# A change to a kernel

A Trainium2 kernel in raw Bass. Each change is traced through the code before it is run; then its result is given, and at the end why.

## The inputs

The reference program's inputs, by name, type and shape:

~~~text
x: float32 [4, 256, 256]
ctx_1024: float32 [4, 256, 128]
g_xattn: float32 [1]
g_ffn: float32 [1]
L0_xattn_in_proj_w: float32 [256, 128]
L0_xattn_conv_w: float32 [256, 4]
L0_xattn_conv_b: float32 [256]
L0_xattn_x_proj_w: float32 [40, 256]
L0_xattn_dt_proj_w: float32 [256, 8]
L0_xattn_dt_proj_b: float32 [256]
L0_xattn_A_log: float32 [256, 16]
L0_xattn_D: float32 [256]
L0_ffn_w_gate: float32 [1024, 256]
L0_ffn_w_up: float32 [1024, 256]
L0_ffn_w_down: float32 [256, 1024]
~~~

## The kernel

This version passes the check below. Parts that the changes do not touch are left out, as marked.

~~~python
import math
from contextlib import ExitStack
import concourse.bass as bass
from concourse import mybir
F32 = mybir.dt.float32
BF16 = mybir.dt.bfloat16
ALU = mybir.AluOpType
ACT = mybir.ActivationFunctionType
AX = mybir.AxisListType
P = 128
B, L, E = 4, 256, 256
DM, DS, DR, DC = 128, 16, 8, 4
I = 1024
HALF = E // P
LC = L // P
NI = I // P
# ... lines 17 to 26 left out
FOLDS = NI.bit_length() - 1
DT0 = 96
class Chain:
    def __init__(self, sem, per_batch):
        self.sem, self.per_batch = sem, per_batch
# ... lines 32 to 34 left out
    def __call__(self, ins):
        self.count += 1
        ins.then_inc(self.sem, 1)
        self.eng.wait_ge(self.sem, self.base + self.count)
    def end(self):
        assert self.count == self.per_batch, (self.count, self.per_batch)
def gated_ssm_ffn(nc, x, ctx_1024, g_xattn, g_ffn, in_proj_w, conv_w, conv_b, x_proj_w, dt_proj_w, dt_proj_b,
                  A_log, D, w_gate, w_up, w_down, ident, hadamard, out):
    stack = ExitStack()
    with stack:
        def sb(name, shape, dt=F32):
            return stack.enter_context(nc.sbuf_tensor(name, shape, dt))
        def sem(name):
            return stack.enter_context(nc.semaphore(name))
# ... lines 49 to 126 left out
        hT = sb("hT", [P, LC, NI, P])
# ... lines 128 to 135 left out
        am2 = sb("am2", [P, LC])
        sc2 = sb("sc2", [P, LC])
        dq2 = sb("dq2", [P, LC])
        tq = ctxs[:].rearrange("p b c d -> p (b c d)")
        q2 = wq[:, 2].rearrange("p (t n) -> p t n", t=LC)
        q2T = sb("q2T", [P, LC, NI, P], BF16)
        ot = sb("ot", [P, LC, E])
        BC, GP, UP = (stack.enter_context(nc.psum_tensor(n, [P, 2 * 512], F32)) for n in ("BC", "GP", "UP"))
        PB, PC = BC[:, 0:512], BC[:, 512:1024]
        PY = stack.enter_context(nc.psum_tensor("PY", [P, 512], F32))
        yg = PY[:].rearrange("p (c e) -> p c e", c=LC)
        X = stack.enter_context(nc.psum_tensor("X", [P, 512], F32))[:]
        bank4, bank5 = GP[:, 0:512], GP[:, 512:1024]
        bank6, bank7 = UP[:, 0:512], UP[:, 512:1024]
        mean1, ve1, nt1 = (UP[:, 8 * i:8 * (i + 1)] for i in range(3))
        wgT = wT[:, 0].rearrange("p (h i) -> p h i", h=HALF)
        wuT = wT[:, 1].rearrange("p (h i) -> p h i", h=HALF)
        wdT = wT[:, 2].rearrange("p (a o) -> p a o", a=NI)
        ld_consts, ld_ctx0, ld_inw, ld_taps, ld_small, ld_ctx, ld_x, ld_had, ld_gate = (
            sem(n) for n in ("ld_consts", "ld_ctx0", "ld_inw", "ld_taps", "ld_small", "ld_ctx", "ld_x", "ld_had",
                             "ld_gate"))
        ld_cb, ld_conv, ld_w = sem("ld_cb"), sem("ld_conv"), [sem(f"ld_w{i}") for i in range(3)]
        zeroed, consts, decay_zeroed = sem("zeroed"), sem("consts"), sem("decay_zeroed")
        pe_setup, act_setup, dve_setup = sem("pe_setup"), sem("act_setup"), sem("dve_setup")
        act_gate, dve_aneg, dve_consts = sem("act_gate"), sem("dve_aneg"), sem("dve_consts")
        dve_stat1, act_r1, dve_r1 = sem("dve_stat1"), sem("act_r1"), sem("dve_r1")
        wabs_done, pe_wsum, dve_winv, pool_wt, dve_wq, pe_wT, dve_wT = (
            sem(n) for n in ("wabs_done", "pe_wsum", "dve_winv", "pool_wt", "dve_wq", "pe_wT", "dve_wT"))
        act_tap, dve_conv, dve_drive = sem("act_tap"), sem("dve_conv"), sem("dve_drive")
        dve_fold = sem("dve_fold")
        pe_B, act_B, act_decay, pool_drive, dve_scan, pe_C, dve_prod, pe_acc = (
            sem(n) for n in ("pe_B", "act_B", "act_decay", "pool_drive", "dve_scan", "pe_C", "dve_prod", "pe_acc"))
        pe_xin, dve_inwk, act_conv, act_u, pe_xdbl, pool_split, act_dtlo, pe_draw = (
            sem(n) for n in ("pe_xin", "dve_inwk", "act_conv", "act_u", "pe_xdbl", "pool_split", "act_dtlo", "pe_draw"))
        act_spread, act_sp, delta_ready, du_ready, act_sz, pe_szT, act_szT, pe_y, dve_x2 = (
            sem(n) for n in ("act_spread", "act_sp", "delta_ready", "du_ready", "act_sz", "pe_szT", "act_szT",
                             "pe_y", "dve_x2"))
        dve_yg = sem("dve_yg")
        pe_drive, pe_BT, act_BT, pe_duT, act_duT = (
# ... lines 175 to 186 stand in the diff
        dve_once = sem("dve_once")
        act_r2_link = Chain(sem("act_r2_link"), 1)
        act_sp_link = Chain(sem("act_sp_link"), 1)
        pool_stage = sem("pool_stage")
        pool_split_link = Chain(sem("pool_split_link"), 2)
        pool_gs, dve_dq = sem("pool_gs"), sem("dve_dq")
        dve_ln_link = Chain(sem("dve_ln_link"), 2)
        pool_ln_link = Chain(sem("pool_ln_link"), 3)
        dve_sc_link = Chain(sem("dve_sc_link"), 2)
        dve_amax = sem("dve_amax")
        act_raw = sem("act_raw")
        low_set = sem("low_set")
        block = stack.enter_context(nc.Block())
        def front_bank(n):
            return bank4 if n < 2 else X
        def BT_part(n):
            return (X if n == 0 else front_bank(n))[:, L:L + LC * DS]
        def duT_bank(n):
            return bank4 if n == 1 else X
        def dt_bank(n):
            return bank5 if n < 2 else X
        def gateT_bank(k):
            return bank6 if k == 0 else X
        def tokens_bank(f):
            return bank6 if f == 0 else X
        def drive_bank(h):
            return (PB, bank7)[h]
        def ffn_bank(f, t):
            return (GP, UP)[t] if f == B - 1 else GP
        def transform_bank(f, t):
            if f < B - 2:
                return GP
            return BC if (f, t) in ((B - 2, 1), (B - 1, 0)) else UP
        def q2_bank(f, t):
            if f < B - 2:
                return bank6
            return X if (f, t) == (B - 1, 1) else PY[:]
        def drives_before(m):
            return m - DVE_DRIVES
        def du_of(n, eng, ops):
            if n >= 2:
                eng.wait_ge(pe_duT, n - 1)
            eng.wait_ge(delta_ready, n + 1)
            ops.tensor_tensor(du[:, n % 2], delta[:, n % 2], u[:, n % 3], ALU.mult).then_inc(du_ready, 1)
        def softplus_tail(n, eng, ops, link, part):
            if part == 0:
                link.begin(eng, n - 1)
                eng.wait_ge(act_sp, n + 1)
                link(ops.tensor_scalar(spm[:], spe[:], 1.0, 1.0, ALU.mult, ALU.add))
                link(ops.tensor_scalar(spm[:], spm[:], 1.0, -1.0, ALU.mult, ALU.add))
                link(ops.tensor_tensor(spm[:], spm[:], spe[:], ALU.subtract))
            if part == 1:
                if n >= 2:
                    eng.wait_ge(act_decay, STEPS * (n - 1))
                link(ops.tensor_tensor(spl[:], spl[:], spm[:], ALU.subtract))
                ops.tensor_tensor(delta[:, n % 2], spl[:], spr[:], ALU.add).then_inc(delta_ready, 1)
            if part == 2:
                du_of(n, eng, ops)
                link.end()
        @block.sync
        def _(sp):
            cr = tiles(ctx_1024)
            sp.dma_start(ctxs[:, 0], cr[:, 0:LC]).then_inc(ld_ctx0, 16)
            sp.dma_start(inw[:], in_proj_w.rearrange("(h p) d -> p h d", p=P)).then_inc(ld_inw, 16)
            with nc.allow_non_contiguous_dma(reason="one value per partition"):
                sp.dma_start(cb[:], conv_b.rearrange("(h p) -> p h", p=P)).then_inc(ld_cb, 16)
            sp.dma_start(xpw[:], x_proj_w).then_inc(ld_small, 16)
            sp.wait_ge(zeroed, 1)
            sp.dma_start(dtw[:, :, DT0:DT0 + DR], dt_proj_w.rearrange("(h p) r -> p h r", p=P)).then_inc(ld_small, 16)
            with nc.allow_non_contiguous_dma(reason="one value per partition"):
                for dst, src in ((dtb, dt_proj_b), (dskip, D)):
                    sp.dma_start(dst[:], src.rearrange("(h p) -> p h", p=P)).then_inc(ld_conv, 16)
            sp.dma_start(ctxs[:, 1:B].rearrange("p b c d -> p (b c) d"), cr[:, LC:B * LC]).then_inc(ld_ctx, 16)
            sp.dma_start(wnat[:, 0].rearrange("p (a h) -> p a h", a=NI),
                         w_gate.rearrange("(a p) h -> p a h", p=P)).then_inc(ld_w[0], 16)
            sp.dma_start(xs[:].rearrange("p b c d -> p (b c) d"), tiles(x)).then_inc(ld_x, 16)
            sp.dma_start(wnat[:, 1].rearrange("p (a h) -> p a h", a=NI),
                         w_up.rearrange("(a p) h -> p a h", p=P)).then_inc(ld_w[1], 16)
# ... lines 265 to 274 stand in the diff
        def _(pe):
            def setup():
                pe.wait_ge(ld_consts, 16)
                pe.wait_ge(ld_ctx0, 16)
                for c in range(LC):
                    last = nc.tensor.transpose(bank4[:, P * c:P * (c + 1)], ctxs[:, 0, c], id32[:])
                last.then_inc(pe_setup, 1)
                pe.wait_ge(ld_inw, 16)
                for h in range(HALF):
                    last = nc.tensor.transpose(bank5[:, P * h:P * (h + 1)], inw[:, h], id32[:])
                last.then_inc(pe_setup, 1)
            def setup_x_dbl():
                pe.wait_ge(ld_small, 16 * 2)
                for h in range(HALF):
                    last = nc.tensor.transpose(PY[:, P * h:P * h + DR + 2 * DS], xpw[:, P * h:P * (h + 1)],
                                               id32[0:DR + 2 * DS, 0:DR + 2 * DS])
                last.then_inc(pe_setup, 1)
            def setup_dt():
                pe.wait_ge(ld_small, 16 * 2)
                for h in range(HALF):
                    last = nc.tensor.transpose(PB[0:DT0 + DR, P * h:P * (h + 1)], dtw[:, h], id32[:])
                last.then_inc(pe_setup, 1)
            def setup_in_proj():
                pe.wait_ge(dve_inwk, 2)
                for k in range(DC):
                    for h in range(HALF):
                        last = nc.tensor.transpose(UP[:, E * k + P * h:E * k + P * (h + 1)], inwk[:, k, h], id32[:])
                last.then_inc(pe_setup, 1)
            def first_in_proj():
                pe.wait_ge(dve_setup, 2)
                for h in range(HALF):
                    last = nc.tensor.matmul(bank4[:, L * h:L * (h + 1)], inw0T[:, P * h:P * (h + 1)], ctxT[:, 0, :],
                                            start=True, stop=True)
                last.then_inc(pe_xin, 1)
            def setup_late():
                pe.wait_ge(ld_ctx, 16)
                pe.wait_ge(act_setup, 1)
                for b in range(1, B):
                    for c in range(LC):
                        at = (b - 1) * L + P * c
# ... lines 315 to 328 left out
            def drive_rows(m, h):
# ... lines 330 to 332 left out
                elif h == 0:
# ... lines 334 to 351 left out
            def du_T(n):
# ... lines 353 to 355 left out
                elif n == 1:
# ... lines 357 to 359 left out
                elif n == 2:
                    pe.wait_ge(act_conv, 2)
                else:
                    pe.wait_ge(act_qT, 2)
# ... lines 364 to 404 left out
            def in_proj(n, h):
                if h > 0:
                    pass
                elif n == 1:
# ... lines 409 to 412 left out
                elif n == 2:
# ... lines 414 to 436 left out
            def dt_proj(n):
# ... lines 438 to 440 left out
                elif n == 1:
# ... lines 442 to 450 left out
            def gate_T(k):
# ... lines 452 to 454 left out
                elif k + 1 < B:
                    pe.wait_ge(act_spread, k + 2)
                else:
                    pe.wait_ge(act_duT, B)
                    pe.wait_ge(act_qT, k - 1)
# ... lines 460 to 464 left out
            def tokens_T(f):
                pe.wait_ge(rounded, f + 1)
                if f == 0:
                    pe.wait_ge(dve_wT, 6)
                elif f + 1 < B:
                    pe.wait_ge(act_szT, f + 2)
                else:
                    pe.wait_ge(act_szT, B)
                    pe.wait_ge(act_qT, B - 1)
# ... lines 474 to 477 left out
                last.then_inc(pe_qT, 1)
            def gate(f, t):
                if f < B - 1:
                    pe.wait_ge(act_qT, f + 1)
                else:
                    pe.wait_ge(dve_qT, 1)
# ... lines 484 to 486 left out
                elif f < B - 1 and t == 0:
                    pe.wait_ge(act_tq, LC * f)
                elif f < B - 1:
                    pe.wait_ge(act_sg, LC * f + 1)
                elif t == 0:
# ... lines 492 to 494 left out
                tokens_by(f, t, wgT, pe_gate)
            def up(f, t):
                if f == B - 1:
                    pe.wait_ge(act_sg, LC * f + t + 1)
                elif t == 0:
                    pe.wait_ge(act_sg, LC * f + 2)
                else:
                    pe.wait_ge(dve_mul, LC * f + 1)
                tokens_by(f, t, wuT, pe_up)
            def tokens_by(f, t, w, done):
                for i in range(2):
                    for h in range(HALF):
                        last = nc.tensor.matmul(ffn_bank(f, t)[:, 512 * i:512 * (i + 1)], qT[:, h, P * t:P * (t + 1)],
                                                w[:, h, 512 * i:512 * (i + 1)],
                                                start=(h == 0), stop=(h == HALF - 1))
                last.then_inc(done, 1)
            def inter_T(f, t):
                if f < B - 1:
                    pe.wait_ge(pool_fold, LC * f + t + 1)
                else:
                    pe.wait_ge(dve_fold, FOLDS * (t + 1))
                if t == 1:
                    pe.wait_ge(act_tp, LC * f + 1)
                    if f < B - 2:
                        pe.wait_ge(act_tq, LC * f + 1)
                elif f < B - 1:
                    pe.wait_ge(dve_mul, LC * f + 2)
                for a in range(NI):
                    last = nc.tensor.transpose(GP[:, P * a:P * (a + 1)], fold[:, t, P * a:P * (a + 1)], id32[:])
                last.then_inc(pe_tp, 1)
            def hadamard_mm(f, t):
                pe.wait_ge(act_tp, LC * f + t + 1)
                if f == t == 0:
                    pe.wait_ge(ld_had, 16)
                if f == B - 2:
                    pe.wait_ge(dve_scan, HALF * B * STEPS)
                    if t == 0:
                        pe.wait_ge(dve_out, LC * (B - 2))
                    else:
                        pe.wait_ge(dve_prod, B * STEPS)
                elif (f, t) == (B - 1, 0):
                    pe.wait_ge(act_tq, LC * f)
                elif f == B - 1:
                    pe.wait_ge(dve_mul, LC * f + 2)
                dst = transform_bank(f, t)
                for a in range(NI):
                    last = nc.tensor.matmul(dst[:, P * a:P * (a + 1)], hT[:, t, a, :], had[:], start=True, stop=True)
# ... lines 542 to 553 stand in the diff
                else:
                    pe.wait_ge(dve_qT, 1)
                for a in range(NI):
                    last = nc.tensor.transpose(q2_bank(f, t).bitcast(BF16)[:, P * a:P * (a + 1)],
                                               q2[:, t, P * a:P * (a + 1)], id16[:])
# ... lines 559 to 565 stand in the diff
                    last = nc.tensor.matmul(q2_bank(f, t)[:, 0:E], q2T[:, t, a, :], wdT[:, a, :],
                                            start=(a == 0), stop=(a == NI - 1))
                last.then_inc(pe_dn, 1)
            def weight_sum():
                pe.wait_ge(wabs_done, 3)
                pe.wait_ge(act_szT, 1)
                nc.tensor.matmul(bank6[:, 0:3], onesf[:], wsum[:], start=True, stop=True).then_inc(pe_wsum, 1)
            def weight_T(i):
                m, part = divmod(i, 2)
                pe.wait_ge(dve_wq, m + 1)
                if i == 0:
                    pe.wait_ge(dve_winv, 1)
                if i >= 2:
                    pe.wait_ge(dve_wT, i - 1)
                if i == 1:
                    pe.wait_ge(act_spread, 2)
                bk = (bank6 if i % 2 == 0 else bank5).bitcast(BF16)
                for k in range(8):
                    if m < 2:
                        blk = wq[:, m].rearrange("p (a h c) -> p h a c", a=NI, h=HALF)[:, part, k, :]
                    else:
                        a, oh = 4 * part + k // 2, k % 2
                        blk = wq[:, m].rearrange("p (o a c) -> p o a c", o=HALF, a=NI)[:, oh, a, :]
                    last = nc.tensor.transpose(bk[:, P * k:P * (k + 1)], blk, id16[:])
                last.then_inc(pe_wT, 1)
            setup()
            first_in_proj()
            setup_x_dbl()
            setup_dt()
            setup_in_proj()
            setup_late()
            x_dbl(0)
            dt_proj(0)
            first_B_T()
            B_rows(0)
            in_proj(1, 0)
            du_T(0)
            B_rows(1)
            C_rows(0)
# ... lines 605 to 675 left out
            drive_rows(14, 0)
            drive_rows(14, 1)
            C_rows(13)
            gate(0, 1)
            drive_rows(15, 0)
            drive_rows(15, 1)
            up(0, 0)
            C_rows(14)
            up(0, 1)
            drive_rows(16, 0)
            drive_rows(16, 1)
            accumulate(12)
            C_rows(15)
            drive_rows(17, 0)
            accumulate(13)
            drive_rows(17, 1)
            accumulate(14)
            dt_proj(3)
            drive_rows(18, 0)
            C_rows(16)
            accumulate(15)
            C_rows(17)
            drive_rows(18, 1)
            accumulate(16)
            inter_T(0, 0)
            drive_rows(19, 0)
            C_rows(18)
            drive_rows(19, 1)
            drive_rows(20, 0)
            hadamard_mm(0, 0)
            drive_rows(20, 1)
            accumulate(17)
            inter_T(0, 1)
            drive_rows(21, 0)
            C_rows(19)
            gate_T(2)
            C_rows(20)
            drive_rows(21, 1)
            hadamard_mm(0, 1)
# ... lines 715 to 721 stand in the diff
            du_T(3)
            gate(1, 0)
            drive_rows(23, 0)
            drive_rows(23, 1)
            gate(1, 1)
            accumulate(20)
            drive_rows(24, 0)
            up(1, 0)
            drive_rows(24, 1)
            C_rows(22)
# ... lines 732 to 738 stand in the diff
            drive_rows(25, 1)
            accumulate(23)
            gate_T(3)
            C_rows(24)
            down(0, 1)
            drive_rows(26, 0)
            C_rows(25)
            drive_rows(26, 1)
            drive_rows(27, 0)
            inter_T(1, 0)
            hadamard_mm(1, 0)
            drive_rows(27, 1)
            C_rows(26)
            accumulate(24)
            inter_T(1, 1)
# ... lines 754 to 760 stand in the diff
            tokens_T(2)
            drive_rows(29, 0)
            gate(2, 0)
            drive_rows(29, 1)
            C_rows(28)
            gate(2, 1)
            drive_rows(30, 0)
            up(2, 0)
            drive_rows(30, 1)
            down(1, 0)
            drive_rows(31, 0)
            up(2, 1)
# ... lines 773 to 779 stand in the diff
            down(1, 1)
            C_rows(31)
            accumulate(30)
            accumulate(31)
            inter_T(2, 0)
            hadamard_mm(2, 0)
            inter_T(2, 1)
            hadamard_mm(2, 1)
            q2_T(2, 0)
            tokens_T(3)
            gate(3, 0)
            down(2, 0)
            up(3, 0)
            gate(3, 1)
            up(3, 1)
            inter_T(3, 0)
            q2_T(2, 1)
            hadamard_mm(3, 0)
            inter_T(3, 1)
            down(2, 1)
            hadamard_mm(3, 1)
            q2_T(3, 0)
            down(3, 0)
            q2_T(3, 1)
            down(3, 1)
        @block.scalar
        def _(act):
            def setup_loads():
                act.dma_start(id32[:], ident).then_inc(ld_consts, 16)
                act.dma_start(cw[:], conv_w.rearrange("(h p) k -> p h k", p=P)).then_inc(ld_taps, 16)
                act.dma_start(gates[:, 0:1], g_xattn.partition_broadcast(P)).then_inc(ld_gate, 16)
                act.dma_start(gates[:, 1:2], g_ffn.partition_broadcast(P)).then_inc(ld_gate, 16)
                act.dma_start(alog[:], A_log.rearrange("(h p) n -> p h n", p=P)).then_inc(ld_gate, 16)
            def first_tap():
                act.wait_ge(consts, 1)
                act.wait_ge(ld_taps, 16)
                act.wait_ge(ld_cb, 16)
                act.wait_ge(pe_xin, 1)
                for h in range(HALF):
# ... lines 819 to 821 left out
            def xpw_out():
                act.wait_ge(pe_setup, 3)
                xp = PY[:, 0:HALF * P].rearrange("p (h k) -> p h k", h=HALF)
                nc.scalar.copy(xpwT[:, :, 0:DT0].rearrange("p h (i k) -> p h i k", i=3),
                               xp[:, :, DR:DR + 2 * DS].unsqueeze(2).to_broadcast([P, HALF, 3, 2 * DS]))
                nc.scalar.copy(xpwT[:, :, DT0:DT0 + DR], xp[:, :, 0:DR]).then_inc(act_setup, 1)
            def dtw_out():
                act.wait_ge(pe_setup, 4)
                nc.scalar.copy(dtwT[DT0:DT0 + DR, :], PB[DT0:DT0 + DR, 0:E]).then_inc(act_setup, 1)
# ... lines 831 to 838 left out
            def inw_out():
                act.wait_ge(pe_setup, 5)
                nc.scalar.copy(inwT[:].rearrange("p k e -> p (k e)"), UP[:]).then_inc(act_setup, 1)
            def ctx_out():
                act.wait_ge(pe_setup, 6)
                nc.scalar.copy(ctxT[:, 1:3], PC.rearrange("p (b l) -> p b l", b=2))
                nc.scalar.copy(ctxT[:, 3], PY[:, 0:L]).then_inc(act_setup, 1)
# ... lines 846 to 854 left out
            def copy_B(m):
                act.wait_ge(pe_B, m + 1)
                nc.scalar.copy(Bs[:, m], PB.rearrange("p (n l) -> p n l", n=NB)).then_inc(act_B, 1)
# ... lines 858 to 870 left out
            def copy_BT(n):
# ... lines 872 to 877 left out
                nc.scalar.copy(BT[:, n % 2], BT_part(n).rearrange("p (c k) -> p c k", c=LC)).then_inc(act_BT, 1)
            def copy_duT(n):
# ... lines 880 to 882 left out
                nc.scalar.copy(duT[:, n % 2], duT_bank(n).rearrange("p (c e) -> p c e", c=LC)).then_inc(act_duT, 1)
# ... lines 884 to 889 left out
            def silu_u(n):
# ... lines 891 to 893 left out
                elif n == 1:
# ... lines 895 to 912 left out
            def high_pieces(n):
# ... lines 914 to 916 left out
                nc.scalar.copy(high[:], front_bank(n)[0:2 * 2 * DS, 0:L]).then_inc(act_high, 1)
                nc.scalar.copy(raw[:], front_bank(n)[0:2 * 2 * DS, 0:L]).then_inc(act_raw, 1)
                nc.scalar.copy(bc3[4 * DS:6 * DS, n], front_bank(n)[4 * DS:6 * DS, 0:L]).then_inc(act_high0, 1)
            def dt_rows(n):
                act.wait_ge(pe_xdbl, n + 1)
                nc.scalar.copy(dtlo[DT0:DT0 + DR, :], front_bank(n)[DT0:DT0 + DR, 0:L]).then_inc(act_dtlo, 1)
# ... lines 923 to 936 left out
                nc.scalar.activation(spl[:], spe[:], ACT.Ln, bias=one_c[:]).then_inc(act_sp, 1)
                link.end()
            def gate_out(k):
                act.wait_ge(pe_szT, k + 1)
                if k >= 1:
                    act.wait_ge(dve_x2, k)
                nc.scalar.activation(szT[:], gateT_bank(k).rearrange("p (c e) -> p c e", c=LC), ACT.Copy,
                                     scale=tg[:, 0:1]).then_inc(act_szT, 1)
            def rstd2(f):
                link = act_r2_link.begin(act, f)
                act.wait_ge(dve_stat2, f + 1)
                link(nc.scalar.activation(ln2[:], mv2[:, :, 1], ACT.Ln, bias=eps_c[:]))
                nc.scalar.activation(r2[:], ln2[:], ACT.Exp, bias=zero_c[:], scale=-0.5).then_inc(act_r2, 1)
                link.end()
            def second_norm(f):
                act.wait_ge(pool_r2, f + 1)
                for c in range(LC):
                    last = nc.scalar.activation(xn[:, c], x2[:, f % 2, c], ACT.Identity, bias=mr2[:, c:c + 1],
                                                scale=rn2[:, c:c + 1])
                last.then_inc(act_xn, 1)
            def scale_tokens(f):
                act.wait_ge(dve_ainv, f + 1)
                for c in range(LC):
                    last = nc.scalar.activation(xn[:, c], xn[:, c], ACT.Identity, bias=magic_c[:], scale=ainv[:, c:c + 1])
                last.then_inc(act_xr, 1)
            def silu_gate(f, t):
                act.wait_ge(pe_gate, LC * f + t + 1)
                act.wait_ge(pool_gs, f + 1)
                nc.scalar.activation(sg[:, t], ffn_bank(f, t)[:], ACT.Silu, bias=zero_c[:], scale=gs[:, t:t + 1]).then_inc(act_sg, 1)
            def inter_out(f, t):
                act.wait_ge(pe_tp, LC * f + t + 1)
                nc.scalar.copy(hT[:, t].rearrange("p a c -> p (a c)"), GP[:]).then_inc(act_tp, 1)
            def quant_down(f, t):
                act.wait_ge(dve_sc, LC * f + t + 1)
                if LC * f + t >= 1:
                    act.wait_ge(rounded_down, LC * f + t)
                nc.scalar.activation(tq, transform_bank(f, t)[:], ACT.Identity, bias=magic_c[:], scale=sc2[:, t:t + 1]
                                     ).then_inc(act_tq, 1)
            def tokens_out_early(f):
# ... lines 976 to 985 stand in the diff
                nc.scalar.preload_act_table_set("natural_log_exp_and_others")
            setup_loads()
            for_silu()
            first_tap()
            xpw_out()
            dtw_out()
            inw_out()
            tanh_gates()
            silu_u(0)
            ctx_out()
            for_exp()
            dt_rows(0)
            weight_abs(0)
            exp_A()
            high_pieces(0)
            softplus(0)
            copy_B(0)
            copy_BT(0)
            first_rstd()
            weight_abs(1)
            decays(0)
            decays(1)
            copy_B(1)
            for_silu()
            copy_duT(0)
            silu_z(0)
            silu_u(1)
            for_exp()
            decays(2)
            dt_rows(1)
            decays(3)
            copy_BT(1)
            high_pieces(1)
            decays(4)
            softplus(1)
            decays(5)
            weight_abs(2)
            gate_out(0)
            decays(6)
# ... lines 1025 to 1039 left out
            decays(12)
            rstd2(0)
            gate_out(1)
            decays(13)
            decays(14)
            second_norm(0)
            decays(15)
            for_silu()
            conv_out(3)
            silu_u(3)
            scale_tokens(0)
            copy_duT(2)
            dt_rows(3)
            tokens_out_early(0)
            copy_BT(3)
            high_pieces(3)
            silu_gate(0, 0)
            silu_z(2)
            silu_gate(0, 1)
            for_exp()
            decays(16)
            decays(17)
            decays(18)
            decays(19)
            decays(20)
            decays(21)
            softplus(3)
            decays(22)
            inter_out(0, 0)
            decays(23)
            rstd2(1)
            quant_down(0, 0)
            second_norm(1)
            inter_out(0, 1)
            scale_tokens(1)
            gate_out(2)
            for_silu()
            silu_z(3)
            tokens_out_early(1)
# ... lines 1079 to 1092 stand in the diff
            decays(30)
            gate_out(3)
            rstd2(2)
            quant_down(1, 0)
            inter_out(1, 1)
            second_norm(2)
            for_silu()
            scale_tokens(2)
            quant_down(1, 1)
# ... lines 1102 to 1111 stand in the diff
            inter_out(2, 1)
            second_norm(3)
            quant_down(2, 0)
            scale_tokens(3)
            silu_gate(3, 0)
            silu_gate(3, 1)
            quant_down(2, 1)
            inter_out(3, 0)
            inter_out(3, 1)
            quant_down(3, 0)
            quant_down(3, 1)
        @block.gpsimd
        def _(pool):
            def drives(m):
                b, j = divmod(m, STEPS)
                pool.wait_ge(act_BT, b + 1)
                pool.wait_ge(act_duT, b + 1)
                if m >= RING + DVE_DRIVES:
                    pool.wait_ge(pe_drive, HALF * drives_before(m - RING + 1))
                for c in range(LC):
                    for n in range(NB):
                        last = nc.gpsimd.tensor_scalar(driveT[:, m % RING, c, n], duT[:, b % 2, c],
                                                       BT[:, b % 2, c, NB * j + n:NB * j + n + 1], 1.0, ALU.mult, ALU.mult)
                last.then_inc(pool_drive, 1)
            def token_factors(f):
                pool.wait_ge(dve_amax, f + 1)
                pool.wait_ge(dve_winv, 1)
                if f >= 1:
                    pool.wait_ge(act_sg, LC * f)
                    pool.wait_ge(dve_mul, LC * f)
                for c in range(LC):
                    nc.gpsimd.tensor_scalar(gs[:, c:c + 1], amax[:, c:c + 1], wmean[:, 0:1], 1.0, ALU.mult, ALU.mult)
                for c in range(LC):
                    last = nc.gpsimd.tensor_scalar(us[:, c:c + 1], amax[:, c:c + 1], wmean[:, 1:2], 1.0, ALU.mult, ALU.mult)
                last.then_inc(pool_gs, 1)
            def round_tokens_early(f):
                pool.wait_ge(act_xr, f + 1)
# ... lines 1149 to 1154 stand in the diff
                pool.wait_ge(act_high, n + 1)
                pool.wait_ge(act_raw, n + 1)
                link(nc.gpsimd.tensor_tensor(rest[:], raw[:], high[:], ALU.subtract))
                link(nc.gpsimd.tensor_scalar(mid[:], rest[:], low_rows[:], 1.0, ALU.mult, ALU.mult))
                nc.gpsimd.tensor_tensor(bc3[0:4 * DS, n], rest[:], mid[:], ALU.subtract).then_inc(pool_split, 1)
                link.end()
            def second_rstd(f):
                link = pool_ln_link.begin(pool, f)
                pool.wait_ge(dve_stat2, f + 1)
                pool.wait_ge(act_r2, f + 1)
                cols = [slice(c, c + 1) for c in range(LC)]
                for c in range(LC):
                    ins = nc.gpsimd.tensor_scalar(ve2[:, cols[c]], mv2[:, c, 1:2], LN_EPS, r2[:, cols[c]], ALU.add, ALU.mult)
                link(ins)
                for c in cols:
                    ins = nc.gpsimd.tensor_scalar(nt2[:, c], ve2[:, c], r2[:, c], -0.5, ALU.mult, ALU.mult)
                link(ins)
                for c in cols:
                    ins = nc.gpsimd.tensor_scalar(rn2[:, c], nt2[:, c], 1.5, r2[:, c], ALU.add, ALU.mult)
                link(ins)
                for c in range(LC):
                    ins = nc.gpsimd.tensor_scalar(mr2[:, cols[c]], mv2[:, c, 0:1], rn2[:, cols[c]], -1.0, ALU.mult, ALU.mult)
                ins.then_inc(pool_r2, 1)
                link.end()
            def fold_tile(f, t, stage):
                if stage == 0:
                    pool.wait_ge(dve_mul, LC * f + t + 1)
                else:
                    pool.wait_ge(pool_stage, (FOLDS - 1) * (LC * f + t) + stage)
                src, dst = ((inter, fold), (fold, inter))[stage % 2]
                done = pool_stage if stage + 1 < FOLDS else pool_fold
                gap = NI >> (stage + 1)
                src, dst = (v[:, t].rearrange("p (g s w) -> p g s w", s=2, w=gap * P) for v in (src, dst))
                nc.gpsimd.tensor_tensor(dst[:, :, 0, :], src[:, :, 0, :], src[:, :, 1, :], ALU.add)
                nc.gpsimd.tensor_tensor(dst[:, :, 1, :], src[:, :, 0, :], src[:, :, 1, :], ALU.subtract).then_inc(done, 1)
            def weight_scale(m):
                pool.wait_ge(dve_winv, 1)
                pool.wait_ge(ld_w[m], 16)
                nc.gpsimd.tensor_scalar(wnat[:, m], wnat[:, m], winv[:, m:m + 1], MAGIC, ALU.mult, ALU.add
# ... lines 1194 to 1295 left out
        def _(dve):
# ... lines 1297 to 1389 left out
            def stats2(f, link):
# ... lines 1391 to 1397 left out
                ins.then_inc(dve_stat2, 1)
# ... lines 1399 to 1402 left out
                link(nc.vector.tensor_reduce(amax[:], xn[:], AX.X, ALU.max, apply_absolute_value=True))
                cols = [slice(c, c + 1) for c in range(LC)]
                for c in cols:
                    ins = nc.vector.tensor_scalar(amax[:, c], amax[:, c], Q_EPS, 1.0 / QB, ALU.max, ALU.mult)
                ins.then_inc(dve_amax, 1)
                dve.wait_ge(dve_amax, f + 1)
                nc.vector.reciprocal(ainv[:], amax[:]).then_inc(dve_ainv, 1)
                link.end()
            def round_tokens(f):
                dve.wait_ge(act_xr, f + 1)
                nc.vector.tensor_scalar(q[:], xn[:], MAGIC + QB - 1, MAGIC, ALU.min, ALU.subtract).then_inc(rounded, 1)
            def tokens_out(f):
                dve.wait_ge(pe_qT, f + 1)
                nc.vector.tensor_scalar(qT[:], X.bitcast(BF16)[:, 0:HALF * L].rearrange("p (h l) -> p h l", h=HALF),
                                        -QB, None, ALU.max).then_inc(dve_qT, 1)
            def gate_times_up(f, t):
                dve.wait_ge(act_sg, LC * f + t + 1)
                dve.wait_ge(pe_up, LC * f + t + 1)
                dve.wait_ge(pool_gs, f + 1)
                nc.vector.scalar_tensor_tensor(out=inter[:, t], in0=ffn_bank(f, t)[:], scalar=us[:, t:t + 1], in1=sg[:, t],
                                               op0=ALU.mult, op1=ALU.mult).then_inc(dve_mul, 1)
            def fold_last(t):
                dve.wait_ge(dve_mul, LC * (B - 1) + t + 1)
                for i in range(FOLDS):
                    src, dst = ((inter, fold), (fold, inter))[i % 2]
                    gap = NI >> (i + 1)
                    src, dst = (v[:, t].rearrange("p (g s w) -> p g s w", s=2, w=gap * P) for v in (src, dst))
                    nc.vector.tensor_tensor(dst[:, :, 0, :], src[:, :, 0, :], src[:, :, 1, :], ALU.add)
                    nc.vector.tensor_tensor(dst[:, :, 1, :], src[:, :, 0, :], src[:, :, 1, :], ALU.subtract).then_inc(dve_fold, 1)
                    if i + 1 < FOLDS:
                        dve.wait_ge(dve_fold, FOLDS * t + i + 1)
            def absmax2(f, t):
                link = dve_sc_link.begin(dve, LC * f + t)
                dve.wait_ge(pe_h, LC * f + t + 1)
                a = am2[:, t:t + 1]
                link(nc.vector.tensor_reduce(a, transform_bank(f, t)[:], AX.X, ALU.max, apply_absolute_value=True))
                link(nc.vector.tensor_scalar(a, a, Q_EPS, 1.0 / QB, ALU.max, ALU.mult))
                nc.vector.reciprocal(sc2[:, t:t + 1], a).then_inc(dve_sc, 1)
                nc.vector.tensor_scalar(dq2[:, t:t + 1], a, wdn[:], None, ALU.mult).then_inc(dve_dq, 1)
# ... lines 1442 to 1450 stand in the diff
                dve.wait_ge(pe_dn, LC * f + t + 1)
                dve.wait_ge(dve_dq, LC * f + t + 1)
                if f >= 1:
                    dve.wait_ge(stored[t], 16 * f)
                nc.vector.scalar_tensor_tensor(out=ot[:, t], in0=q2_bank(f, t)[:, 0:E], scalar=dq2[:, t:t + 1],
                                               in1=x2[:, f % 2, t], op0=ALU.mult, op1=ALU.add).then_inc(dve_out, 1)
            def weight_means():
                dve.wait_ge(pe_wsum, 1)
                dve.wait_ge(act_gate, 1)
                link_once(nc.vector.tensor_scalar(wmean[:], bank6[:, 0:3], 1.0 / (2 * P * I), Q_EPS, ALU.mult, ALU.max))
                nc.vector.tensor_tensor(wdn[:], wmean[:, 2:3], tg[:, 1:2], ALU.mult)
                nc.vector.reciprocal(winv[:], wmean[:]).then_inc(dve_winv, 1)
            def weight_round(m):
                dve.wait_ge(pool_wt, m + 1)
                nc.vector.tensor_scalar(wq[:, m], wnat[:, m], MAGIC + 1.0, MAGIC, ALU.min, ALU.subtract).then_inc(dve_wq, 1)
            def weight_out(i):
                dve.wait_ge(pe_wT, i + 1)
                nc.vector.tensor_scalar(wT[:].rearrange("p m n -> p (m n)")[:, I * i:I * (i + 1)],
                                        (bank6 if i % 2 == 0 else bank5).bitcast(BF16), -1.0, None, ALU.max
                                        ).then_inc(dve_wT, 1)
            def first_norm():
                dve.wait_ge(ld_x, 16)
                for i in range(B * LC):
                    last = nc.vector.bn_stats(st1[:, i], xs[:, i // LC, i % LC])
                link_once(last)
                for i in range(B * LC):
                    last = nc.vector.bn_aggr(mv1[:, i], st1[:, i])
                last.then_inc(dve_stat1, 1)
                dve.wait_ge(dve_stat1, 1)
                dve.wait_ge(act_setup, 3)
                nc.vector.tensor_copy(mean1, mv1[:, :, 0])
                link_once(nc.vector.tensor_scalar(ve1, mv1[:, :, 1], LN_EPS, None, ALU.add))
            pick_rows()
            first_tokens_out()
            first_inw_out()
            inw_taps()
            first_conv()
            first_norm()
            negate_A()
# ... lines 1490 to 1647 left out
def tiles(t):
    return t.rearrange("b l n -> (b l) n").rearrange("(c p) n -> p c n", p=P)
# ... lines 1650 to 1670 left out
~~~

## The check

Each version is built for the chip and then run in the instruction-level simulator with its race detector on. The run must end, and the outputs must be finite and agree with the reference within bounds. A version can fail by a data race, a semaphore race, a deadlock, NaN or inf, wrong values, a read of memory that it has not written, or a refusal by the build. The simulator fills memory that was never written with NaN and refuses most reads of bytes that still belong to an earlier tile. The race detector takes semaphore waits and drains, with what follows from them, as order. Queue order serves between TensorE's matmuls and transposes, except in the row-tile case below; on another engine it does not order a compute instruction's write after an earlier compute instruction's read, whatever the distance. It also counts as data races, when nothing orders them, two engines on one PSUM bank and 32-partition quadrant, reads included; two matmuls from different row tiles of one tiling mode into one bank and quadrant; and two Pool instructions in which different Q7 cores both read or both write the same 16 partitions, the cores being counted from each operand's start partition. A wait on an engine's compute instruction covers its earlier compute instructions. Most reads of SBUF or PSUM bytes last written under another tensor's name are refused, padding included.

## Change 1, to the kernel above

~~~diff
--- before.py
+++ after.py
@@ -175,12 +175,13 @@
             sem(n) for n in ("pe_drive", "pe_BT", "act_BT", "pe_duT", "act_duT"))
         act_high, act_high0, pool_diag = sem("act_high"), sem("act_high0"), sem("pool_diag")
         pool_r2, act_xn, dve_ainv, act_xr = (sem(n) for n in ("pool_r2", "act_xn", "dve_ainv", "act_xr"))
-        dve_stat2, act_r2, rounded, pe_qT, dve_qT, pe_gate, pe_up, act_sg, dve_mul, act_qT, act_q2T = (
+        dve_stat2, act_r2, rounded, pe_qT, dve_qT, pe_gate, pe_up, act_sg, dve_mul, act_qT = (
             sem(n) for n in ("dve_stat2", "act_r2", "rounded", "pe_qT", "dve_qT", "pe_gate", "pe_up", "act_sg", "dve_mul",
-                          "act_qT", "act_q2T"))
+                          "act_qT"))
         pool_fold, pe_tp, act_tp, pe_h, dve_sc, act_tq, rounded_down, pe_q2T, dve_q2T, pe_dn, dve_out = (
             sem(n) for n in ("pool_fold", "pe_tp", "act_tp", "pe_h", "dve_sc", "act_tq", "rounded_down", "pe_q2T", "dve_q2T",
                              "pe_dn", "dve_out"))
+        turned = [sem(f"turned_{t}") for t in range(LC)]
         stored = [sem(f"stored_{t}") for t in range(LC)]
         pool_front_link = Chain(sem("pool_front_link"), 4)
         dve_front_link = Chain(sem("dve_front_link"), 3)
@@ -265,10 +266,22 @@
             sp.dma_start(wnat[:, 2].rearrange("p (o i) -> p o i", o=HALF),
                          w_down.rearrange("(o p) i -> p o i", p=P)).then_inc(ld_w[2], 16)
             sp.dma_start(had[:], hadamard).then_inc(ld_had, 16)
-            for b in range(B):
-                for t in range(LC):
-                    sp.wait_ge(dve_out, LC * b + t + 1)
-                    sp.dma_start(tiles(out)[:, LC * b + t], ot[:, t]).then_inc(stored[t], 16)
+            def turn_down(f, t):
+                sp.wait_ge(rounded_down, LC * f + t + 1)
+                if f >= 1:
+                    sp.wait_ge(pe_dn, LC * (f - 1) + t + 1)
+                sp.dma_start(q2T[:, t], q2[:, t], transpose=True).then_inc(turned[t], 16)
+            def store(b, t):
+                sp.wait_ge(dve_out, LC * b + t + 1)
+                sp.dma_start(tiles(out)[:, LC * b + t], ot[:, t]).then_inc(stored[t], 16)
+            for f in range(B - 2):
+                turn_down(f, 0)
+                turn_down(f, 1)
+                store(f, 0)
+                store(f, 1)
+            for f in range(B - 2, B):
+                store(f, 0)
+                store(f, 1)
             for t in range(LC):
                 sp.wait_ge(stored[t], 16 * B)
         @block.tensor
@@ -542,12 +555,7 @@
                 last.then_inc(pe_h, 1)
             def q2_T(f, t):
                 pe.wait_ge(rounded_down, LC * f + t + 1)
-                if f < B - 2:
-                    if f + t > 0:
-                        pe.wait_ge(dve_out, LC * f + t)
-                    else:
-                        pe.wait_ge(act_qT, 1)
-                elif (f, t) == (B - 2, 0):
+                if (f, t) == (B - 2, 0):
                     pe.wait_ge(dve_x2, B)
                 elif (f, t) != (B - 1, 1):
                     pe.wait_ge(dve_out, LC * f + t)
@@ -559,7 +567,11 @@
                 last.then_inc(pe_q2T, 1)
             def down(f, t):
                 if f < B - 2:
-                    pe.wait_ge(act_q2T, LC * f + t + 1)
+                    pe.wait_ge(turned[t], 16 * (f + 1))
+                    if f + t > 0:
+                        pe.wait_ge(dve_out, LC * f + t)
+                    else:
+                        pe.wait_ge(act_qT, 1)
                 else:
                     pe.wait_ge(dve_q2T, LC * (f - B + 2) + t + 1)
                 for a in range(NI):
@@ -715,7 +727,6 @@
             accumulate(18)
             drive_rows(22, 0)
             drive_rows(22, 1)
-            q2_T(0, 0)
             C_rows(21)
             tokens_T(1)
             accumulate(19)
@@ -732,7 +743,6 @@
             accumulate(21)
             down(0, 0)
             accumulate(22)
-            q2_T(0, 1)
             C_rows(23)
             drive_rows(25, 0)
             up(1, 1)
@@ -754,7 +764,6 @@
             drive_rows(28, 0)
             accumulate(25)
             hadamard_mm(1, 1)
-            q2_T(1, 0)
             accumulate(26)
             C_rows(27)
             drive_rows(28, 1)
@@ -773,7 +782,6 @@
             drive_rows(31, 1)
             C_rows(29)
             accumulate(27)
-            q2_T(1, 1)
             accumulate(28)
             C_rows(30)
             accumulate(29)
@@ -976,10 +984,6 @@
                 act.wait_ge(pe_qT, f + 1)
                 nc.scalar.copy(qT[:], tokens_bank(f).bitcast(BF16)[:, 0:HALF * L].rearrange("p (h l) -> p h l", h=HALF)
                                ).then_inc(act_qT, 1)
-            def q2_out_early(f, t):
-                act.wait_ge(pe_q2T, LC * f + t + 1)
-                nc.scalar.copy(q2T[:, t], q2_bank(f, t).bitcast(BF16).rearrange("p (a c) -> p a c", a=NI)
-                               ).then_inc(act_q2T, 1)
             def for_silu():
                 nc.scalar.preload_act_table_set("silu_and_others")
             def for_exp():
@@ -1079,14 +1083,12 @@
             quant_down(0, 1)
             copy_duT(3)
             silu_gate(1, 0)
-            q2_out_early(0, 0)
             silu_gate(1, 1)
             for_exp()
             decays(24)
             decays(25)
             decays(26)
             decays(27)
-            q2_out_early(0, 1)
             decays(28)
             decays(29)
             inter_out(1, 0)
@@ -1102,10 +1104,8 @@
             tokens_out_early(2)
             silu_gate(2, 0)
             silu_gate(2, 1)
-            q2_out_early(1, 0)
             for_exp()
             decays(31)
-            q2_out_early(1, 1)
             inter_out(2, 0)
             rstd2(3)
             for_silu()
@@ -1149,6 +1149,8 @@
                 nc.gpsimd.tensor_scalar(q[:], xn[:], MAGIC + QB - 1, MAGIC, ALU.min, ALU.subtract).then_inc(rounded, 1)
             def round_down_early(f, t):
                 pool.wait_ge(act_tq, LC * f + t + 1)
+                if f >= 1:
+                    pool.wait_ge(turned[t], 16 * f)
                 nc.gpsimd.tensor_scalar(q2[:, t], tq, MAGIC + QB - 1, MAGIC, ALU.min, ALU.subtract).then_inc(rounded_down, 1)
             def split(n):
                 link = pool_split_link.begin(pool, n)
@@ -1442,9 +1444,13 @@
                 link.end()
             def round_down(f, t):
                 dve.wait_ge(act_tq, LC * f + t + 1)
+                if f == B - 2:
+                    dve.wait_ge(turned[t], 16 * f)
                 nc.vector.tensor_scalar(q2[:, t], tq, MAGIC + QB - 1, MAGIC, ALU.min, ALU.subtract).then_inc(rounded_down, 1)
             def q2_out(f, t):
-                dve.wait_ge(pe_q2T, LC * f + t + 1)
+                dve.wait_ge(pe_q2T, LC * (f - B + 2) + t + 1)
+                if f == B - 2:
+                    dve.wait_ge(pe_dn, LC * (f - 1) + t + 1)
                 nc.vector.tensor_scalar(q2T[:, t], q2_bank(f, t).bitcast(BF16).rearrange("p (a c) -> p a c", a=NI),
                                         -QB, None, ALU.max).then_inc(dve_q2T, 1)
             def result(f, t):
~~~

### Trace

1. Hunks in order.
- Semaphores: `act_q2T` goes, `turned[0..1]` arrive.
- Sync: the store loop becomes `turn_down`/`store`. For f=0,1 a DMA transposes `q2[:, t]` into `q2T[:, t]`.
- `q2_T`: the branch for f < 2 goes.
- `down`: for f < 2 it waits on `turned[t]`, plus `dve_out` or `act_qT`.
- PE stream: `q2_T(0,0)`, `(0,1)`, `(1,0)`, `(1,1)` go.
- ACT: `q2_out_early` and its four calls go.
- Pool: `round_down_early` gains `turned[t] >= 16*f` for f >= 1.
- DVE: `round_down` waits `turned[t] >= 16*f` at f=2. `q2_out` waits `pe_q2T` rebased by 4, and `pe_dn` at f=2.

2. Is the transpose legal? The source `q2` is a view of `wq[:, 2]`, 2 x 1024 elements, which PE transposed with `id16` and read into bitcast BF16 banks, so it is a 2-byte type. The destination `q2T` is `sb("q2T", [P, LC, NI, P], BF16)`. The Trainium skill's DMA page asks for HWDGE, an SBUF destination, a 2-byte dtype, partitions in multiples of 16 and 32-byte alignment. SP is HWDGE, there are 128 partitions, and each t slice is 2048 bytes from the last. The base of `q2T` follows three 8-byte tensors, and whether the allocator rounds to 32 bytes is not printed. That stays a small risk.

3. Does the layout agree? PE made `q2T[c, t, a, p] = q2[p, t, 128*a + c]`. The DMA has input [128, 1024] and output [128, 8, 128]. A plain transpose has 1024 rows, and the output offers them as 8 blocks of 128 partitions, the same formula if row r = 128*a + c goes to block a, partition c. The element count is 131072 on both sides. The Trainium skill does not say how a 3-D output is filled. The block reading is the natural one, and it is what `down` needs with `wdT[:, a, :]`. This is a residual risk, not a shown fault.

4. Are values changed by dropping the ACT copy? The removed `nc.scalar.copy` applied no clamp, so a pure move replaces a pure move. For `q2T`, the `-QB` clamp exists only in `q2_out` for f >= 2, which is kept.

5. Who writes q2 before the DMA reads it? `turn_down(0,0)` waits `rounded_down >= 1`, (0,1) waits 2, (1,0) waits 3, (1,1) waits 4. For these the early function on Pool appears to serve; its calls are left out. The fifth increment comes after `act_tq` 5, and `quant_down(2,0)` waits `rounded_down >= 4`. So an increment from DVE cannot satisfy SP's wait for 4 early.

6. Overwrites of q2. Pool at (1,0) waits `turned[0] >= 16`, full completion of the first transpose; (1,1) waits `turned[1] >= 16`. DVE at (2,0) and (2,1) waits 32 on its own semaphore. At f=3 `round_down` has no such wait. The last reader is then `q2_T(2,t)` on PE, and both of those precede `hadamard_mm(3,0)` in the PE stream, whose result leads through `pe_h`, `dve_sc` and `act_tq` to the write. TensorE matmuls complete in program order. Closed.

7. Overwrites of q2T. `turn_down(1,0)` waits `pe_dn >= 1`, so `down(0,0)` has read. `turn_down(1,1)` waits 2, so `down(0,1)` has read. At f=2 `q2_out(2,0)` waits `pe_dn >= 3` and (2,1) waits 4, which are `down(1,0)` and `down(1,1)`. Those followed `turned` 32, so the DMA writes are ordered too. At f=3 `q2_T(3,0)` stands after `down(2,1)` in the stream, so the `pe_q2T` wait covers the read.

8. Are the rebased counts right? `q2_T` now runs for (2,0), (2,1), (3,0), (3,1), giving `pe_q2T` 1 to 4. `q2_out` waits `2*(f-2)+t+1`, which is 1, 2, 3, 4. `down` for f >= 2 waits on `dve_q2T` as before.

9. Can two DMAs share `turned[t]` in flight? The DMA page warns that partial increments of two DMAs can mix. For t=0 the second DMA needs `rounded_down` 3, which Pool gives only after `turned[0] >= 16`. It also needs `pe_dn >= 1`, which comes after PE's own wait for 16. So 16 belongs wholly to the first, and 32 to the second. The same holds for t=1.

10. Do two transposes overlap? (0,0) and (0,1) may both be in flight, but both are issued from SP. The skill's corruption warning concerns different streams, and all printed transposing DMAs sit on SP. Their destinations differ by t.

11. PSUM `bank6` now sees only `down` for f < 2. Before `down(0,0)`, `tokens_T(0)` wrote it and ACT read it; `down` waits `act_qT >= 1`. Earlier weight transposes were closed by `dve_wT >= 6` in `tokens_T(0)`. `down(0,1)` waits `dve_out >= 1`, `down(1,0)` waits 2, `down(1,1)` waits 3, so each result is read before the next matmul. `hadamard_mm(2,0)` writes UP after `dve_out >= 4`. `bank7` drives lie in another bank.

12. What else did the removed waits order? The `act_q2T` wait told PE that ACT had reached `silu_gate(1,0)` or `decays(27)`. GP writes have their own waits: `gate(1,0)` on `act_tq` 2, `inter_T(1,1)` on `act_tp` 3 and `act_tq` 3, `gate(2,0)` on `act_tq` 4. ACT's rewrite of `qT` goes through `pe_qT`, and `tokens_T(2)` follows `up(1,1)` on PE. `hT[:, 0]` is rewritten after `pe_tp` 3, and that transpose follows `hadamard_mm(0,0)`.

13. The `dve_out` waits also move later on PE. `dve_out >= 1` was met before `accumulate(23)` and is now met at `down(0,1)` after it. Could a DVE write of `x2` for batch 2 lean on that? The writer of `x2` is left out. The result of (0,1) reads the same slot and was already fed by a `down` after `accumulate(23)`, so that old wait could not have covered both halves. A separate wait is likely, but the deciding lines are left out.

14. Is there a cycle through SP? After both transposes of f=0, SP waits `dve_out` 1 and 2, fed by `down(0,0)` and `down(0,1)`, which need only `turned` at 16. Then `turn_down(1,0)` needs `rounded_down` 3 and `pe_dn` 1. `down(1,0)` needs `dve_out` 2 anyway, so the store in front adds no new requirement. `turn_down(1,1)` needs `rounded_down` 4 and no later store. `store(1,0)` then gives `stored[0]` its 32 before the result for f=2 needs it. The last stores bring each `stored[t]` to 64. Pool's wait for 16 at f=1 depends only on f=0 work. No cycle is seen.

15. Weighing: no fault is shown in the printed lines. The riskiest new access is the DMA write of `q2T[:, t]` at f=1, closed by `sp.wait_ge(pe_dn, LC * (f - 1) + t + 1)`. Its read on PE is closed by `pe.wait_ge(turned[t], 16 * (f + 1))`. The remaining doubt is the block layout or alignment of the transpose, then the unseen `x2` ordering. The forecast is that the version passes.

Verdict before the run: it passes the check (chance of passing: 72 in 100).

### Result

The version passed the check. It also gave the right result on a Trainium2 chip.

## Why change 1 passed

A near version failed with a semaphore race:

~~~text
SemaphoreRace: SP (I-69) increments semaphore 185:turned from 16 to 32 and is not ordered after PE (I-1026)'s wait for it >= 16, which can be met by SP (I-67) (incremented it to 16) and also by this update: on hardware the wait may pass after either.
~~~

From that version to this one:

~~~diff
--- before.py
+++ after.py
@@ -176,10 +176,11 @@
         act_high, act_high0, pool_diag = sem("act_high"), sem("act_high0"), sem("pool_diag")
         pool_r2, act_xn, dve_ainv, act_xr = (sem(n) for n in ("pool_r2", "act_xn", "dve_ainv", "act_xr"))
-        dve_stat2, act_r2, rounded, pe_qT, dve_qT, pe_gate, pe_up, act_sg, dve_mul, act_qT, turned = (
+        dve_stat2, act_r2, rounded, pe_qT, dve_qT, pe_gate, pe_up, act_sg, dve_mul, act_qT = (
             sem(n) for n in ("dve_stat2", "act_r2", "rounded", "pe_qT", "dve_qT", "pe_gate", "pe_up", "act_sg", "dve_mul",
-                          "act_qT", "turned"))
+                          "act_qT"))
         pool_fold, pe_tp, act_tp, pe_h, dve_sc, act_tq, rounded_down, pe_q2T, dve_q2T, pe_dn, dve_out = (
             sem(n) for n in ("pool_fold", "pe_tp", "act_tp", "pe_h", "dve_sc", "act_tq", "rounded_down", "pe_q2T", "dve_q2T",
                              "pe_dn", "dve_out"))
+        turned = [sem(f"turned_{t}") for t in range(LC)]
         stored = [sem(f"stored_{t}") for t in range(LC)]
         pool_front_link = Chain(sem("pool_front_link"), 4)
@@ -270,5 +271,5 @@
                 if f >= 1:
                     sp.wait_ge(pe_dn, LC * (f - 1) + t + 1)
-                sp.dma_start(q2T[:, t], q2[:, t], transpose=True).then_inc(turned, 16)
+                sp.dma_start(q2T[:, t], q2[:, t], transpose=True).then_inc(turned[t], 16)
             def store(b, t):
                 sp.wait_ge(dve_out, LC * b + t + 1)
@@ -567,5 +568,5 @@
             def down(f, t):
                 if f < B - 2:
-                    pe.wait_ge(turned, 16 * (LC * f + t + 1))
+                    pe.wait_ge(turned[t], 16 * (f + 1))
                     if f + t > 0:
                         pe.wait_ge(dve_out, LC * f + t)
@@ -1150,5 +1151,5 @@
                 pool.wait_ge(act_tq, LC * f + t + 1)
                 if f >= 1:
-                    pool.wait_ge(turned, 16 * (LC * (f - 1) + t + 1))
+                    pool.wait_ge(turned[t], 16 * f)
                 nc.gpsimd.tensor_scalar(q2[:, t], tq, MAGIC + QB - 1, MAGIC, ALU.min, ALU.subtract).then_inc(rounded_down, 1)
             def split(n):
@@ -1445,5 +1446,5 @@
                 dve.wait_ge(act_tq, LC * f + t + 1)
                 if f == B - 2:
-                    dve.wait_ge(turned, 16 * (LC * (f - 1) + t + 1))
+                    dve.wait_ge(turned[t], 16 * f)
                 nc.vector.tensor_scalar(q2[:, t], tq, MAGIC + QB - 1, MAGIC, ALU.min, ALU.subtract).then_inc(rounded_down, 1)
             def q2_out(f, t):
~~~

In the passing version the easiest thing to break is the count that tells PE a transpose has landed. `turn_down(0, 0)` and `turn_down(0, 1)` are issued by SP with only `rounded_down` waits between them, so both DMAs can be in flight.

The near version counted both on one `turned`. PE's wait for 16, likely the one in `down(0, 0)`, was not ordered before SP (I-69) raised the count from 16 to 32. I-67 and I-69 are likely these two transposes. The rule is this: a later update that can also meet a wait must be ordered after it or after the increments that it counts, and here it was ordered after neither. The DMA page gives the harm: engines finish independently, so part of one DMA's increments plus part of the other's can make 16 before `q2T[:, 0]` has landed.

Now `.then_inc(turned[t], 16)` gives each half its own semaphore. The next increment of `turned[t]`, at f=1, stands behind `sp.wait_ge(pe_dn, LC * (f - 1) + t + 1)`. That is met only by `down(0, t)`, which comes after PE's wait for 16. It is also behind `rounded_down` 3 or 4, reached after Pool's `turned[t]` wait for 16. After 32 nothing increments it again, so the waits of `down(1, t)` and DVE's `round_down` are unambiguous. The same `pe_dn` wait protects the old `q2T[:, t]` data.

The trace in hindsight. Step 9 decided it: one semaphore per half, with the second increment behind both PE's and Pool's waits for 16. Step 14 is false in saying that `down(0,0)` and `down(0,1)` "need only `turned` at 16": `down(0, 0)` also waits `act_qT` 1 and `down(0, 1)` also waits `dve_out` 1; neither makes a cycle. The block layout and alignment doubts of steps 2 and 3 rested on a guess about the transpose's output order and the allocator; the simulator pass and the correct chip result settle them for this kernel. Step 13's doubt about `x2` rested on left-out lines; the checker found no race there. Step 5 rested on the left-out calls of the early rounding on Pool.

To carry over. When a copy moves to DMAs that can be in flight together, check that every increment after the one a wait expects is ordered behind that wait or behind the increments that the wait counts, as a semaphore per buffer half and a consumer wait before its reuse do here.
